# A change to a kernel

A Trainium2 kernel in raw Bass. Each change is traced through the code before it is run; then its result is given, and at the end why.

## The inputs

From the reference program:

~~~python
kernel_name = 'mk_macaron_d1_jaxref_r4_01ad4f'
~~~

The reference program's inputs, by name, type and shape:

~~~text
L0_attn_hidden_states: float32 [2, 2048, 256]
L0_attn_Wq: float32 [512, 256]
L0_attn_bq: float32 [512]
L0_attn_Wk: float32 [512, 256]
L0_attn_bk: float32 [512]
L0_attn_Wv: float32 [512, 256]
L0_attn_bv: float32 [512]
L0_attn_Wo: float32 [256, 512]
L0_attn_bo: float32 [256]
L0_ffn_w_gate: float32 [704, 256]
L0_ffn_w_up: float32 [704, 256]
L0_ffn_w_down: float32 [256, 704]
~~~

## The kernel

This version passes the check below. Parts that the changes do not touch are left out, as marked.

~~~python
from contextlib import ExitStack
import numpy as np
import concourse.bass as bass
from concourse import mybir
F32 = mybir.dt.float32
F32R = mybir.dt.float32r
ALU = mybir.AluOpType
ACT = mybir.ActivationFunctionType
AX_X = mybir.AxisListType.X
P = 128
BLOCK = 16
SIX = 6.0
# ... lines 13 to 18 left out
def macaron_kernel(nc, x_in, wq, bq, wk, bk, wv, bv, wo, bo, w_gate, w_up, w_down, out):
    T, D = x_in.shape
    I = w_gate.shape[0]
    E = wq.shape[0]
    B = 2
    S = T // B
    NT = T // P
    NS = S // P
    KD = D // P
    KE = E // P
# ... lines 29 to 43 left out
    NL = D + 2
# ... lines 45 to 51 left out
    with ctx:
        def sb(name, shape, dt=F32, at=ctx):
            return at.enter_context(nc.sbuf_tensor(name, shape, dt))
# ... lines 55 to 66 left out
        nv = sb("nv", [P, KD, NL + D], F32R)
        bqk = sb("bqk", [P, KD])
        rk_row = sb("rk_row", [P, D])
# ... lines 70 to 83 left out
        c_neg = sb("c_neg", [P, ZB])
        ffn = ExitStack()
        z = sb("z", [P, Z], at=ffn)
        y = sb("y", [P, Z], at=ffn)
        yabs_sb = sb("yabs_sb", [P, Z], at=ffn)
        rounded = sb("rounded", [P, Z], at=ffn)
        grid = sb("grid", [P, Z], at=ffn)
        zq = sb("zq", [P, Z + HR], at=ffn)
        amax = sb("amax", [P, ZB], at=ffn)
        s_up = sb("s_up", [P, ZB], at=ffn)
        s_inv = sb("s_inv", [P, ZB], at=ffn)
        s_neg = sb("s_neg", [P, 2, ZB], at=ffn)
        T_hi = sb("T_hi", [P, 2, HK + 1 + KD, P], F32R, at=ffn)
        T_lo = sb("T_lo", [P, 2, HK + KD, P], F32R, at=ffn)
        silu = sb("silu", [P, I], at=ffn)
        down = sb("down", [P, 2, D], at=ffn)
        wq_s = sb("wq_s", [P, KE, D], at=ffn)
# ... lines 101 to 107 stand in the diff
        xjunk = sb("xjunk", [P, 4, D], at=ffn)
        wraw = sb("wraw", [P, NW * I], at=ffn)
        wy = sb("wy", [P, 2, I], at=ffn)
        wrnd = sb("wrnd", [P, I], at=ffn)
        wgrid = sb("wgrid", [P, 2, I], at=ffn)
        wst = sb("wst", [P, KD, P], at=ffn)
        wsm = sb("wsm", [P, 4, NW * HB], at=ffn)
        wk_s = sb("wk_s", [P, KE, D + 2], at=ffn)
        wv_s = sb("wv_s", [P, KE, D], at=ffn)
        wo_s = sb("wo_s", [P, KD, E], at=ffn)
        wv_d = sb("wv_d", [P, KE, D], at=ffn)
        ffn.close()
        att = ExitStack()
        k_hi = sb("k_hi", [P, KD, S], F32R, at=att)
        k_lo = sb("k_lo", [P, KD, S], F32R, at=att)
        q_hi = sb("q_hi", [P, KD, QT * P], F32R, at=att)
        q_lo = sb("q_lo", [P, KD, QT * P], F32R, at=att)
# ... lines 125 to 145 left out
        bank5 = ps("bank5", [P, 5, 512])
# ... lines 147 to 153 left out
        yabs = flat5[:, 3 * 512:3 * 512 + Z]
        dn = bank_b[:, 0:D]
        dn_last = bank4[:, 1, 0:D]
        wabs = (flat5[:, 3 * 512:3 * 512 + I], bank2[:].rearrange("p a n -> p (a n)")[:, 0:I])
        m_bank = bank4[:, 2, :]
        woT_bank = (bank_b[:], bank2[:, 0, :])
        nv_bank = bank_b[:]
        rk_sum, bv_sum = bank4[:, 2, 0:D], bank4[:, 2, D:2 * D]
        row_bank = bank5[0:1, 4, 512 - (D + 1):512]
        bq_sum = bank2[:, 0, 0:1 + KD]
        bq_row = xjunk[0:1].rearrange("p a d -> p (a d)")[:, 0:D + 1]
        ident_set, ident_done, half_set, neg_set = (sem("ident_set"), sem("ident_done"), sem("half_set"),
                                                    sem("neg_set"))
        gate_in, mixed_in, up_in, wd_in = sem("gate_in"), sem("mixed_in"), sem("up_in"), sem("wd_in")
        qk_in, wv_in, wo_in, b_in = sem("qk_in"), sem("wv_in"), sem("wo_in"), sem("b_in")
        x_parts = ((0, 4), (4, 8), (8, 16), (16, 24), (24, 32))
        x_in_s = [sem(f"x_in{n}") for n in range(len(x_parts))]
# ... lines 171 to 177 stand in the diff
        total_done, nmean_done, stats_done = sem("total_done"), sem("nmean_done"), sem("stats_done")
        var_eps, rstd_done, nmr_done = sem("var_eps"), sem("rstd_done"), sem("nmr_done")
        gu_done, silu_done, gu_read, xn_done = sem("gu_done"), sem("silu_done"), sem("gu_read"), sem("xn_done")
        gate_done = sem("gate_done")
        amax_done, up_done, inv_done = sem("amax_done"), sem("up_done"), sem("inv_done")
        neg_done = sem("neg_done")
        y_done, yx_done, abs_done = sem("y_done"), sem("yx_done"), sem("abs_done")
        rnd_done, grid_done, zq_done = sem("rnd_done"), sem("grid_done"), sem("zq_done")
        T_done, hi_done, sub_done, lo_done = sem("T_done"), sem("hi_done"), sem("sub_done"), sem("lo_done")
        vector_lo, late_hi, late_lo = sem("vector_lo"), sem("late_hi"), sem("late_lo")
        dn_done, down_done, x_new, x_last = sem("dn_done"), sem("down_done"), sem("x_new"), sem("x_last")
        o_eps, o_rstd, o_nmr = sem("o_eps"), sem("o_rstd"), sem("o_nmr")
        xk_done, xk2_done, kT_done, khi_done, klo_done = (sem("xk_done"), sem("xk2_done"), sem("kT_done"),
                                                          sem("khi_done"), sem("klo_done"))
        r_done, r_std, rb_done = sem("r_done"), sem("r_std"), sem("rb_done")
        xt_done, xvhi_done, xvlo_done, ones_set = sem("xt_done"), sem("xvhi_done"), sem("xvlo_done"), sem("ones_set")
        last_set, half_done, ahi_done, alo_done = sem("last_set"), sem("half_done"), sem("ahi_done"), sem("alo_done")
# ... lines 195 to 208 left out
        def spread(ap, n):
            return ap.unsqueeze(2).to_broadcast([P, n, BLOCK])
# ... lines 211 to 316 left out
        def _(sp):
            rows = x_in.rearrange("(t p) d -> p t d", p=P)
            def load_x(n):
                t = slice(*x_parts[n])
                sp.dma_start(x[:, t, :], rows[:, t, :]).then_inc(x_in_s[n], 16)
# ... lines 322 to 335 left out
            for n, b in enumerate((bq, bk, bv)):
                sp.dma_start(b3[:, n, :], b.rearrange("(p j) -> p j", p=P)).then_inc(b_in, 16)
# ... lines 338 to 341 left out
            sp.dma_start(bo_row[:], bo.rearrange("(a d) -> a d", a=1).to_broadcast([P, D])).then_inc(b_in, 16)
# ... lines 343 to 353 left out
        def _(pool):
# ... lines 355 to 360 left out
            def inverse_std(n):
                t = slice(QT * n, QT * (n + 1))
                pool.wait_ge(stats_done, NT + QT * (n + 1))
                nc.gpsimd.tensor_tensor(out=var[:, t], in0=var[:, t], in1=eps_all[:, t],
                                        op=ALU.add).then_inc(var_eps, 1)
# ... lines 366 to 369 left out
                nc.gpsimd.tensor_tensor(out=nmr[:, t], in0=nmean[:, t], in1=rstd[:, t],
                                        op=ALU.mult).then_inc(nmr_done, 1)
            pool.wait_ge(half_set, 2)
            def group_std(g):
                q = slice(4 * g, 4 * g + 4)
                if g != 2:
                    pool.wait_ge(x_var, input_variances(4 * g + 3))
                    nc.gpsimd.tensor_tensor(out=var[:, q], in0=var[:, q], in1=eps_all[:, q],
                                            op=ALU.add).then_inc(x_eps, 1)
# ... lines 379 to 384 left out
                nc.gpsimd.tensor_tensor(out=nmr[:, q], in0=nmean[:, q], in1=rstd[:, q],
                                        op=ALU.mult).then_inc(g_nmr, 1)
            def output_std(g):
                q = slice(4 * g, 4 * g + 4)
                pool.wait_ge(stats_done, 4 * (g + 1))
                nc.gpsimd.tensor_tensor(out=var[:, q], in0=var[:, q], in1=eps_all[:, q],
                                        op=ALU.add).then_inc(o_eps, 1)
# ... lines 392 to 395 left out
                nc.gpsimd.tensor_tensor(out=nmr[:, q], in0=nmean[:, q], in1=rstd[:, q],
                                        op=ALU.mult).then_inc(o_nmr, 1)
            def weight_q(i):
# ... lines 399 to 401 left out
                last = nc.gpsimd.tensor_tensor(out=blocks(wraw[:, c]), in0=blocks(wgrid[:, i % 2, :]),
                                               in1=spread(wsm[:, 2, i * HB:(i + 1) * HB], HB), op=ALU.mult)
                if i >= 4:
                    for half in range(2):
                        last = nc.gpsimd.tensor_tensor(
                            out=blocks(wst[:, i - 4, half * HR:(half + 1) * HR]),
                            in0=blocks(wgrid[:, i % 2, HK * P:I]),
                            in1=spread(wsm[:, 2, i * HB + HK * P // BLOCK:(i + 1) * HB], HR // BLOCK), op=ALU.mult)
                last.then_inc(wc["q"], 1)
            def weight_y(i):
                pool.wait_ge(wc["inv"], SCALED[i])
                if i >= 2:
                    pool.wait_ge(wc["abs"], i - 1)
                    pool.wait_ge(wc["rnd"], i - 1)
                nc.gpsimd.tensor_tensor(out=blocks(wy[:, i % 2, :]), in0=blocks(wraw[:, i * I:(i + 1) * I]),
                                        in1=spread(wsm[:, 3, i * HB:(i + 1) * HB], HB),
                                        op=ALU.mult).then_inc(wc["y_pool"], 1)
            def bias_column():
                pool.wait_ge(b_in, 16 * 4)
# ... lines 421 to 429 stand in the diff
                                        op=ALU.subtract).then_inc(aw["wv_d"], 1)
            def output_bias():
                pool.wait_ge(aw["rows_s"], 2)
                nc.gpsimd.tensor_tensor(out=bias_row[:], in0=bias_row[:], in1=bo_row[:],
                                        op=ALU.add).then_inc(aw["bias"], 1)
            def ffn_step(f):
                def residual(t, par):
                    pool.wait_ge(down_done, (NT - 1) * f + t + 1)
                    nc.gpsimd.tensor_tensor(out=x[:, t, :], in0=x[:, t, :], in1=down[:, par, :],
                                            op=ALU.add).then_inc(x_new, 1)
                def negative_scales(k, par):
                    pool.wait_ge(amax_done, number(f, k))
                    pool.wait_ge(zq_done, number(f, k) - 2)
                    nc.gpsimd.tensor_scalar(out=s_neg[:, par, :], in0=amax[:], scalar1=TINY * SIX, scalar2=-1.0 / SIX,
                                            op0=ALU.max, op1=ALU.mult).then_inc(neg_done, 1)
                def scaled_by_pool(k):
                    lo = 0 if whole(f, k) else I
                    pool.wait_ge(inv_done, number(f, k))
                    pool.wait_ge(rnd_done, number(f, k) - 1)
                    nc.gpsimd.tensor_tensor(out=blocks(y[:, lo:Z]), in0=blocks(z[:, lo:Z]),
                                            in1=spread(s_inv[:, lo // BLOCK:ZB], (Z - lo) // BLOCK),
                                            op=ALU.mult).then_inc(yx_done, 1)
                def quantised(k, par):
# ... lines 453 to 462 left out
                    for lo, hi, to in pieces:
                        nb = (hi - lo) // BLOCK
                        last = nc.gpsimd.tensor_tensor(out=blocks(zq[:, to:to + hi - lo]), in0=blocks(grid[:, lo:hi]),
                                                       in1=spread(s_neg[:, par, lo // BLOCK:hi // BLOCK], nb),
                                                       op=ALU.mult)
                    last.then_inc(zq_done, 1)
                def step(c, par):
                    if whole(f, c + 2):
                        pool.wait_ge(inv_done, number(f, c + 2))
                        negative_scales(c + 2, par)
                    if hidden(c - 1) and c < NT:
                        residual(c - 1, 1 - par)
                    if hidden(c + 2) and ahead(c + 2):
                        scaled_by_pool(c + 2)
                    if chain(c + 1) and not late(c + 1):
                        quantised(c + 1, 1 - par)
                    if f == 0 and c >= 0 and c % 4 == 0 and c // 4 + 2 < NT // 4:
                        group_std(c // 4 + 2)
# ... lines 481 to 486 stand in the diff
            weight_y(0)
            weight_y(1)
            weight_y(2)
            weight_q(0)
            weight_q(1)
            group_std(0)
            weight_q(2)
            weight_q(3)
            bias_column()
            first_ffn(-5, 1)
            broadcast_biases()
            value_weights_less_last()
            first_ffn(-4, 0)
            pool.wait_ge(wc["y"], 2)
            weight_y(5)
            group_std(1)
            first_ffn(-3, 1)
# ... lines 504 to 508 left out
            pool.wait_ge(aw["bias"], 1)
# ... lines 510 to 513 left out
            def add_bias(t):
# ... lines 515 to 520 left out
                nc.gpsimd.tensor_tensor(out=x[:, t, :], in0=x[:, t, :], in1=bias_row[:],
                                        op=ALU.add).then_inc(xb_done, 1)
            def keys_normalised(g):
# ... lines 524 to 528 left out
                for a in range(4):
                    t = NS + 4 * g + a
                    nc.gpsimd.tensor_scalar(out=xn[:, a, :], in0=x[:, t, :], scalar1=nmean[:, t:t + 1],
                                            scalar2=rstd[:, t:t + 1], op0=ALU.add,
                                            op1=ALU.mult).then_inc(xk2_done, 1)
# ... lines 534 to 538 left out
            def sum_inputs_normalised(g):
# ... lines 540 to 543 left out
                for a in range(4):
                    t = NS + 4 * g + a
                    nc.gpsimd.tensor_scalar(out=xt[:, 4 * (g % 2) + a, :], in0=x[:, t, :], scalar1=nmean[:, t:t + 1],
                                            scalar2=rstd[:, t:t + 1], op0=ALU.add,
                                            op1=ALU.mult).then_inc(xt_done, 1)
# ... lines 549 to 600 left out
        def _(dve):
# ... lines 602 to 605 left out
            def group_statistics(g):
# ... lines 607 to 612 left out
                nc.vector.tensor_scalar(out=nmean[:, q], in0=mv[:, q, 0], scalar1=-1.0, scalar2=None,
                                        op0=ALU.mult).then_inc(g_stats, 1)
                nc.vector.tensor_scalar(out=var[:, q], in0=mv[:, q, 1], scalar1=EPS, scalar2=None,
                                        op0=ALU.add).then_inc(g_stats, 1)
# ... lines 617 to 619 left out
            def weight_scales(n, first, last):
# ... lines 621 to 624 left out
                nc.vector.tensor_scalar(out=wsm[:, 1, c], in0=wsm[:, 0, c], scalar1=TINY * SIX, scalar2=INV_SIX_UP,
                                        op0=ALU.max, op1=ALU.mult).then_inc(wc["up"], 1)
                nc.vector.tensor_scalar(out=wsm[:, 2, c], in0=wsm[:, 0, c], scalar1=TINY * SIX, scalar2=-1.0 / SIX,
                                        op0=ALU.max, op1=ALU.mult).then_inc(wc["neg"], 1)
# ... lines 629 to 631 left out
            def weight_y(i):
# ... lines 633 to 635 left out
                nc.vector.tensor_tensor(out=blocks(wy[:, i % 2, :]), in0=blocks(wraw[:, i * I:(i + 1) * I]),
                                        in1=spread(wsm[:, 3, i * HB:(i + 1) * HB], HB),
                                        op=ALU.mult).then_inc(wc["y"], 1)
            def weight_grid(i):
# ... lines 640 to 645 left out
                nc.vector.scalar_tensor_tensor(out=wrnd[:], in0=wabs_i, scalar=ROUND, in1=wy[:, i % 2, :],
                                               op0=ALU.max, op1=ALU.add).then_inc(wc["rnd"], 1)
# ... lines 648 to 652 left out
            def row_term(t):
                if t:
                    dve.wait_ge(r_done, t)
                nc.vector.scalar_tensor_tensor(out=st_junk[:, 1, :], in0=x[:, t, :], scalar=nmean[:, t:t + 1],
                                               in1=rk_row[:], op0=ALU.add, op1=ALU.mult,
                                               accum_out=r_all[:, t:t + 1]).then_inc(r_done, 1)
            def row_terms_whole(n):
                t = slice(QT * n, QT * (n + 1))
                dve.wait_ge(r_done, QT * (n + 1))
                nc.vector.tensor_tensor(out=r_all[:, t], in0=r_all[:, t], in1=rstd[:, t],
                                        op=ALU.mult).then_inc(r_std, 1)
                dve.wait_ge(r_std, n + 1)
                nc.vector.tensor_scalar(out=r_all[:, t], in0=r_all[:, t], scalar1=r0[:], scalar2=None,
                                        op0=ALU.add).then_inc(rb_done, 1)
            def ffn_step(f):
                def product(t):
                    dve.wait_ge(silu_done, NT * f + t + 1)
                    dve.wait_ge(gu_done, NT * f + t + 1)
                    if t and whole(f, t - 1):
                        wait_scaled(dve, f, t - 1)
                    nc.vector.tensor_tensor(out=z[:, 0:I], in0=gu[:, I:G], in1=silu[:],
                                            op=ALU.mult).then_inc(gu_read, 1)
                def scales(k, par):
# ... lines 676 to 686 left out
                    nc.vector.scalar_tensor_tensor(out=s_up[:, n], in0=amax[:, n], scalar=TINY * SIX,
                                                   in1=c_up[:, n], op0=ALU.max, op1=ALU.mult).then_inc(up_done, 1)
                    if not whole(f, k):
                        if f or between(k, 2 - LEAD, NT - 1):
                            dve.wait_ge(zq_done, number(f, k) - 2)
                        nc.vector.scalar_tensor_tensor(out=s_neg[:, par, n], in0=amax[:, n], scalar=TINY * SIX,
                                                       in1=c_neg[:, n], op0=ALU.max, op1=ALU.mult)
# ... lines 694 to 697 left out
                def to_grid(k):
# ... lines 699 to 703 left out
                    nc.vector.scalar_tensor_tensor(out=rounded[:, lo:hi], in0=abs_k, scalar=ROUND,
                                                   in1=y_k[:, lo:hi], op0=ALU.max,
                                                   op1=ALU.add).then_inc(rnd_done, 1)
# ... lines 707 to 712 left out
                def scaled(k):
                    lo, hi = part(k)
                    dve.wait_ge(inv_done, number(f, k))
                    if lo == I:
                        nc.vector.tensor_tensor(out=blocks(y[:, I:Z]), in0=blocks(z[:, I:Z]),
                                                in1=spread(s_inv[:, HB:ZB], D // BLOCK),
                                                op=ALU.mult).then_inc(yx_done, 1)
                    else:
                        nc.vector.tensor_tensor(out=blocks((z if last(k) else y)[:, 0:I]), in0=blocks(z[:, 0:I]),
                                                in1=spread(s_inv[:, 0:HB], HB),
                                                op=ALU.mult).then_inc(y_done, 1)
# ... lines 724 to 774 left out
                def quantised_late(k, par):
                    dve.wait_ge(grid_done, number(f, k))
                    dve.wait_ge(T_done, number(f, k - 1))
                    nc.vector.tensor_tensor(out=blocks(zq[:, 0:I]), in0=blocks(grid[:, 0:I]),
                                            in1=spread(s_neg[:, par, 0:HB], HB), op=ALU.mult)
                    nc.vector.tensor_tensor(out=blocks(zq[:, I:I + HR]), in0=blocks(grid[:, I - HR:I]),
                                            in1=spread(s_neg[:, par, HB - HR // BLOCK:HB], HR // BLOCK),
                                            op=ALU.mult).then_inc(zq_done, 1)
                def residual_last():
                    dve.wait_ge(dn_done, NT * (f + 1))
                    nc.vector.scalar_tensor_tensor(out=x[:, NT - 1, :], in0=dn_last, scalar=0.5, in1=x[:, NT - 1, :],
                                                   op0=ALU.mult, op1=ALU.add).then_inc(x_last, 1)
                def step(c, par):
                    blocks_of(c, par)
                    if hidden(c + 3):
                        product(c + 3)
# ... lines 791 to 799 left out
                return step, blocks_of, product, residual_last, scales, to_grid, scaled, lower
# ... lines 801 to 829 left out
            def queries_lower(n, e):
                dve.wait_ge(qhi_done, KD * n + e + 1)
                nc.vector.scalar_tensor_tensor(out=q_lo[:, e, :], in0=query_bank(n, e), scalar=bqk[:, e:e + 1],
                                               in1=q_hi[:, e, :].bitcast(F32), op0=ALU.add,
# ... lines 834 to 862 left out
            def shift_of(n):
# ... lines 864 to 866 left out
                nc.vector.tensor_tensor(out=mr[:], in0=m2[:], in1=r, op=ALU.add).then_inc(mr_done, 1)
# ... lines 868 to 879 left out
            def new_x(n, a):
                t = QT * n + a
                dve.wait_ge(ri_done, t + 1)
                nc.vector.scalar_tensor_tensor(out=x[:, t, :], in0=out_bank(n, a)[:, 0:D], scalar=rinv[:, a:a + 1],
                                               in1=x[:, t, :], op0=ALU.mult, op1=ALU.add).then_inc(x_att, 1)
# ... lines 885 to 890 left out
                for a in which[1:]:
                    inverse_sum(n, a)
                    new_x(n, a - 1)
                new_x(n, which[-1])
            def keys_normalised(g):
                dve.wait_ge(o_nmr, NG + g + 1)
                dve.wait_ge(kT_done, NG + g)
                for a in range(2 if g == NG - 1 else 4):
                    t = NS + 4 * g + a
                    nc.vector.tensor_scalar(out=xn[:, a, :], in0=x[:, t, :], scalar1=nmean[:, t:t + 1],
                                            scalar2=rstd[:, t:t + 1], op0=ALU.add,
                                            op1=ALU.mult).then_inc(xk2_done, 1)
            dve.wait_ge(dn_done, NT - 1)
            keys_lower(0, 0)
            first_residual_last()
            dve.wait_ge(aw["bq_s"], 2)
            queries_lower(0, 0)
# ... lines 908 to 914 stand in the diff
            keys_lower(0, 2)
            keys_lower(0, 3)
            for c in range(1, CH):
                running_top(0, c)
            for n in range(1, NQ):
                if n == HQ:
                    maximum(n - 1)
                    shift_of(n - 1)
                    keys_lower(1, 0)
                    shifted(n - 1, 0)
                    shifted(n - 1, 1)
                    sums_lower(n - 2, 0)
                    shifted(n - 1, 2)
                    sums_lower(n - 2, 1)
                    shifted(n - 1, 3)
                    queries_lower(n, 0)
                    queries_lower(n, 1)
# ... lines 932 to 1040 left out
        def _(act):
# ... lines 1042 to 1044 left out
            nc.scalar.activation(neg_ident[:], ident[:], ACT.Copy, scale=-1.0).then_inc(neg_set, 1)
            nc.scalar.activation(nv[:, KD - 1, D:NL], ident[:, P - 2:P], ACT.Copy).then_inc(last_set, 1)
            def upper_group(n):
                _, hi_dst, lo_dst, _ = groups[n]
                act.wait_ge(wc["T"], n + 1)
                nc.scalar.activation(hi_dst, group_bank(n, hi_dst), ACT.Copy).then_inc(wc["hi"], 1)
            def lower_group(n):
                _, hi_dst, lo_dst, _ = groups[n]
                act.wait_ge(wc["sub"], n + 1)
                nc.scalar.activation(lo_dst, group_bank(n, hi_dst), ACT.Copy).then_inc(wc["lo"], 1)
# ... lines 1055 to 1068 left out
            def minus_means(g):
                q = slice(4 * g, 4 * g + 4)
                act.wait_ge(x_tot, 4 * (g + 1))
                nc.scalar.activation(nmean[:, q], total[:, q], ACT.Copy, scale=-1.0 / D)
                nc.scalar.activation(nmean_s[:, q], total[:, q], ACT.Copy, scale=-1.0 / D / ROOT).then_inc(x_nm, 1)
            def x_variances(first, last):
                act.wait_ge(x_nm, first // 4 + 1)
                for t in range(first, last):
                    nc.scalar.activation(xjunk[:, t % 4, :], x[:, t, :], ACT.Square, scale=1.0 / ROOT,
                                         bias=nmean_s[:, t:t + 1], accum_out=var[:, t:t + 1]).then_inc(x_var, 1)
            def m_upper():
                act.wait_ge(aw["m"], 1)
                nc.scalar.activation(m_hi[:].rearrange("p a d -> p (a d)"), m_bank, ACT.Copy).then_inc(aw["m_hi"], 1)
            def m_lower():
                act.wait_ge(aw["m_sub"], 1)
                nc.scalar.activation(m_lo[:].rearrange("p a d -> p (a d)"), m_bank, ACT.Copy).then_inc(aw["m_lo"], 1)
            def query_row():
                act.wait_ge(aw["row"], 1)
                act.wait_ge(x_var, 8)
                act.wait_ge(wc["grid"], NW)
                nc.scalar.activation(bq_row, row_bank, ACT.Copy).then_inc(aw["row_s"], 1)
            def query_bias():
                act.wait_ge(aw["bq"], 1)
                nc.scalar.activation(r0[:], bq_sum[:, 0:1], ACT.Copy).then_inc(aw["bq_s"], 1)
                nc.scalar.activation(bqk[:], bq_sum[:, 1:1 + KD], ACT.Copy).then_inc(aw["bq_s"], 1)
            def woT_out(n):
                act.wait_ge(aw["woT"], n + 1)
                nc.scalar.activation(woT[:, 2 * n:2 * n + 2, :].rearrange("p a d -> p (a d)"), woT_bank[n],
                                     ACT.Copy).then_inc(aw["woT_s"], 1)
            def nv_upper():
                act.wait_ge(aw["nv"], KD)
                nc.scalar.activation(nv[:, :, 0:D], nv_bank.rearrange("p (a d) -> p a d", d=D),
                                     ACT.Copy).then_inc(aw["nv_hi"], 1)
            def nv_lower():
# ... lines 1103 to 1111 stand in the diff
                    act.wait_ge(x_in_s[t // 8 + 1], 16)
                act.wait_ge(x_var, input_variances(t) - 1)
                nc.scalar.activation(xjunk[:, 2, :], x[:, t, :], ACT.Identity,
                                     accum_out=total[:, t:t + 1]).then_inc(x_tot, 1)
            def minus_input_mean(t):
                act.wait_ge(x_tot, input_variances(t))
                nc.scalar.activation(nmean[:, t:t + 1], total[:, t:t + 1], ACT.Copy, scale=-1.0 / D)
                nc.scalar.activation(nmean_s[:, t:t + 1], total[:, t:t + 1], ACT.Copy,
                                     scale=-1.0 / D / ROOT).then_inc(x_nm, 1)
            def input_variance(t):
                act.wait_ge(x_nm, 2 + t - 11)
                nc.scalar.activation(xjunk[:, 3, :], x[:, t, :], ACT.Square, scale=1.0 / ROOT,
                                     bias=nmean_s[:, t:t + 1], accum_out=var[:, t:t + 1]).then_inc(x_var, 1)
            def mean_of(t, n):
                if n:
                    act.wait_ge(stats_done, n)
                nc.scalar.activation(st_junk[:, 0, :], x[:, t, :], ACT.Identity,
                                     accum_out=total[:, bass.ds(t, 1)]).then_inc(total_done, 1)
            def minus_mean(t, n):
                act.wait_ge(total_done, n + 1)
                nc.scalar.activation(nmean[:, bass.ds(t, 1)], total[:, bass.ds(t, 1)], ACT.Copy, scale=-1.0 / D)
                nc.scalar.activation(nmean_s[:, bass.ds(t, 1)], total[:, bass.ds(t, 1)], ACT.Copy,
                                     scale=-1.0 / D / ROOT).then_inc(nmean_done, 1)
            def variance_of(t, n):
                act.wait_ge(nmean_done, n + 1)
                nc.scalar.activation(st_junk[:, 0, :], x[:, t, :], ACT.Square, scale=1.0 / ROOT,
                                     bias=nmean_s[:, bass.ds(t, 1)],
# ... lines 1139 to 1143 left out
            def keys_upper(b, g):
# ... lines 1145 to 1147 left out
                nc.scalar.activation(k_hi[:, :, g * 512:(g + 1) * 512], keys_bank(b, g),
                                     ACT.Copy).then_inc(khi_done, 1)
            def keys_normalised(t):
                act.wait_ge(o_nmr, t // 4 + 1)
                nc.scalar.activation(keys_input(0, t // 4, t % 4), x[:, t, :], ACT.Identity, scale=rstd[:, t:t + 1],
                                     bias=nmr[:, t:t + 1]).then_inc(xk_done, 1)
            def keys_normalised_rest():
                act.wait_ge(o_nmr, 2 * NG)
                act.wait_ge(kT_done, 2 * NG - 1)
                for a in (2, 3):
                    t = NT - 4 + a
                    nc.scalar.activation(keys_input(1, NG - 1, a), x[:, t, :], ACT.Identity, scale=rstd[:, t:t + 1],
                                         bias=nmr[:, t:t + 1]).then_inc(xk2_done, 1)
            def sums_upper(m, kd):
# ... lines 1162 to 1168 left out
                nc.scalar.activation(sums_hi(m, kd), sum_bank[:, kd, :], ACT.Copy).then_inc(ahi_done, 1)
            def sums_rest(m, kd):
                act.wait_ge(asub_done, kd + 1)
                nc.scalar.activation(sums_lo(m, kd), sum_bank[:, kd, :], ACT.Copy).then_inc(alo_done, 1)
# ... lines 1173 to 1175 left out
            def ffn_step(f):
# ... lines 1177 to 1190 left out
                def down_out(t, par):
# ... lines 1192 to 1194 left out
                    nc.scalar.activation(down[:, par, :], dn, ACT.Copy, scale=0.5).then_inc(down_done, 1)
                def bank_of(k):
                    return T_bank(k).rearrange("p a (n t) -> p (a n) t", t=P)
                def chain_upper(k, par):
# ... lines 1199 to 1201 left out
                    nc.scalar.activation(T_hi[:, par, t, :], bank[:, t, :], ACT.Copy).then_inc(hi_done, 1)
                def late_upper(k, par):
                    bank = bank_of(k)
                    act.wait_ge(T_done, number(f, k))
                    nc.scalar.activation(T_hi[:, par, 0:4, :], bank[:, 0:4, :], ACT.Copy).then_inc(late_hi, 1)
                    nc.scalar.activation(T_hi[:, par, 4:8:3, :], bank[:, 4:8:3, :], ACT.Copy).then_inc(hi_done, 1)
                def chain_rest(k, par):
# ... lines 1209 to 1211 left out
                    last = nc.scalar.activation(T_lo[:, par, t, :], bank[:, t, :], ACT.Copy)
                    if hidden(k):
                        last = nc.scalar.activation(T_hi[HR:P, par, HK + KD, :], bank[HR:P, HK + KD, :], ACT.Copy)
# ... lines 1215 to 1220 left out
                def normalise(t):
# ... lines 1222 to 1227 left out
                    nc.scalar.activation(z[:, I:Z], x[:, t, :], ACT.Identity, scale=rstd[:, bass.ds(t, 1)],
                                         bias=nmr[:, bass.ds(t, 1)]).then_inc(xn_done, 1)
# ... lines 1230 to 1347 left out
            def queries_upper(n):
                if n:
                    act.wait_ge(s_done, CH * n)
                for e in range(KD):
                    act.wait_ge(q_done, KD * n + e + 1)
                    nc.scalar.activation(q_hi[:, e, :], query_bank(n, e), ACT.Identity, bias=bqk[:, e:e + 1],
                                         scale=1.0).then_inc(qhi_done, 1)
            def sum_inputs_upper(b, g):
# ... lines 1356 to 1362 left out
                nc.scalar.activation(xv[:, 4 * g:4 * g + 4, 0:D - 1], of[:, :, 0:D - 1], ACT.Copy).then_inc(xvhi_done, 1)
            def evacuate(n, c):
# ... lines 1365 to 1370 left out
                if n % HQ != 1 and n >= 2 and c == 2:
                    act.wait_ge(proj_done, QT * (n - 1))
                if n == HQ and c == 12:
                    act.wait_ge(proj_done, QT * n)
                if n == HQ + 1 and c == 0:
                    act.wait_ge(xvlo_done, 2 * NG)
                nc.scalar.activation(score_buf(n, c), score_bank(c), ACT.Copy).then_inc(evac_done, 1)
            def exponential(n, c):
                act.wait_ge(diff_done, CH * n + c + 1)
                p = score_buf(n, c)
                nc.scalar.activation(p, p, ACT.Exp, scale=SCALE).then_inc(exp_done, 1)
            def p_upper(n, c):
                g = CH * n + c
                act.wait_ge(exp_done, g + 1)
                if g >= PR:
                    act.wait_ge(pv_done, g - PR + 1)
                else:
# ... lines 1388 to 1401 stand in the diff
            evacuate(0, 0)
            keys_upper(0, 2)
            evacuate(0, 1)
            keys_upper(0, 3)
            evacuate(0, 2)
            for g in range(1, NG):
                sum_inputs_upper(0, g)
                evacuate(0, g + 2)
            for c in range(NG + 2, CH):
                evacuate(0, c)
            for n in range(1, NQ):
                if n == HQ:
                    keys_upper(1, 0)
                    for c in range(2):
                        exponential(n - 1, c)
                        sums_upper(n - 2, c)
                        p_upper(n - 1, c)
# ... lines 1419 to 1538 left out
        def _(pe):
            def transpose(dst, src):
                return nc.tensor.transpose(dst, src, ident[:])
            def transpose_to(dst, src, first):
                return nc.tensor.matmul(dst, lhsT=src, rhs=ident[:], is_transpose=True, start=first, stop=True,
                                        skip_group_check=True)
            pe.wait_ge(ident_done, 1)
            def product(dst, left, right, first=True):
                for j in range(KE):
                    last = nc.tensor.matmul(dst, lhsT=left[:, j, :], rhs=right[:, j, :],
                                            start=first and j == 0, stop=j == KE - 1, skip_group_check=True)
                return last
            def key_query_product():
                pe.wait_ge(qk_in, 16 * 2)
                product(m_bank[:, 0:D], wq_s[:, :, 0:P], wk_s[:, :, 0:D])
            def key_query_rest(j):
                last = nc.tensor.matmul(m_bank[:, D:2 * D], lhsT=wq_s[:, j, P:2 * P], rhs=wk_s[:, j, 0:D],
                                        start=False, stop=j == KE - 1, skip_group_check=True)
                if j == KE - 1:
                    last.then_inc(aw["m"], 1)
            def key_query_lower():
                pe.wait_ge(aw["m_hi"], 1)
                nc.tensor.matmul(m_bank, lhsT=neg_ident[:], rhs=m_hi[:].rearrange("p a d -> p (a d)"), start=False,
                                 stop=True, skip_group_check=True).then_inc(aw["m_sub"], 1)
            def query_row(j):
                if j == 0:
                    pe.wait_ge(aw["bk"], 1)
                last = nc.tensor.matmul(row_bank, lhsT=b3[:, 0, j:j + 1], rhs=wk_s[:, j, 0:D + 1], start=j == 0,
                                        stop=j == KE - 1, skip_group_check=True)
                if j == KE - 1:
                    last.then_inc(aw["row"], 1)
            def query_bias():
                pe.wait_ge(aw["row_s"], 1)
                one = ident[0:1, 0:1]
                cols = [bq_row[:, D:D + 1].to_broadcast([1, P])] + [bq_row[:, e * P:(e + 1) * P] for e in range(KD)]
                for n, col in enumerate(cols):
                    last = nc.tensor.matmul(bq_sum[:, n:n + 1], lhsT=col, rhs=one, start=n == 0, stop=True,
                                            skip_group_check=True)
                last.then_inc(aw["bq"], 1)
            def transpose_wo(n):
                pe.wait_ge(wo_in, 16)
                for j in (2 * n, 2 * n + 1):
                    for ft in range(KD):
                        last = transpose(woT_bank[n][:, (j % 2) * D + ft * P:(j % 2) * D + (ft + 1) * P],
                                         wo_s[:, ft, :].rearrange("f (p j) -> f j p", j=KE)[:, j, :])
                last.then_inc(aw["woT"], 1)
            def value_output_product(dt):
                if dt == 0:
                    pe.wait_ge(aw["woT_s"], 2)
                    pe.wait_ge(aw["wv_d"], 1)
                product(nv_bank[:, dt * D:(dt + 1) * D], wv_d[:, :, dt * P:(dt + 1) * P], woT,
                        dt == 0).then_inc(aw["nv"], 1)
            def value_output_lower():
                pe.wait_ge(aw["nv_hi"], 1)
                nc.tensor.matmul(nv_bank.rearrange("p (a d) -> p a d", d=D), lhsT=neg_ident[:], rhs=nv[:, :, 0:D],
                                 start=False, stop=True, skip_group_check=True).then_inc(aw["nv_sub"], 1)
            def key_bias_row():
# ... lines 1596 to 1602 stand in the diff
                nc.tensor.matmul(group_bank(n, hi_dst), lhsT=neg_ident[:], rhs=hi_dst, start=False, stop=True,
                                 skip_group_check=True).then_inc(wc["sub"], 1)
            def keep_running(n):
                for _ in range(n):
                    nc.tensor.matmul(bank5[:, 3, :], lhsT=neg_ident[:], rhs=groups[0][1], start=True, stop=True)
            def transpose_group(n):
                srcs, hi_dst, _, pieces = groups[n]
                pe.wait_ge(wc["q"], pieces)
                if n < G1:
                    if n >= 3:
                        pe.wait_ge(wc["lo"], n - 2)
                elif n == G1:
                    pe.wait_ge(aw["nv_lo"], 1)
                elif n == G1 + 1:
                    pe.wait_ge(aw["bq_s"], 2)
                elif n == G1 + 2:
                    pe.wait_ge(wc["lo"], n - 1)
                to = group_bank(n, hi_dst)
# ... lines 1621 to 1658 left out
            def chain_lower(f, c, par):
                pe.wait_ge(hi_done, number(f, c))
                if hidden(c):
                    for bank in range(2):
                        last = nc.tensor.matmul(bank2[:, bank, :], lhsT=neg_ident[:],
                                                rhs=T_hi[:, par, 4 * bank:4 * bank + 4, :],
                                                start=False, stop=True, skip_group_check=True)
                else:
                    last = nc.tensor.matmul(bank2[:, 1, P:3 * P], lhsT=neg_ident[:],
                                            rhs=T_hi[:, par, HK:HK + KD, :],
                                            start=False, stop=True, skip_group_check=True)
                last.then_inc(sub_done, 1)
            def sums_subtracted(m, kd):
                pe.wait_ge(ahi_done, KD * m + kd + 1)
                nc.tensor.matmul(sum_bank[:, kd, :], lhsT=neg_ident[:], rhs=sums_hi(m, kd), start=False, stop=True,
                                 skip_group_check=True).then_inc(asub_done, 1)
            def project(m, *which):
# ... lines 1676 to 1680 left out
                for a in which:
# ... lines 1682 to 1688 left out
                    for i, (part, kd, lo, hi) in enumerate(terms):
                        last = nc.tensor.matmul(out_bank(m, a)[:, 0:hi - lo], lhsT=part(m, kd)[:, q],
                                                rhs=nv[:, kd, lo:hi], start=i == 0, stop=i == len(terms) - 1,
                                                skip_group_check=True)
# ... lines 1693 to 1855 left out
            def scores(n, c):
                pe.wait_ge(qlo_done, KD * n + 1 if c == 0 else KD * (n + 1))
                pe.wait_ge(klo_done, NG + NG if n >= HQ else c // 4 + 1)
                if c == 1 and n and n != HQ:
                    pe.wait_ge(m_done, n)
                if c >= 2:
                    pe.wait_ge(evac_done, CH * n + c - 1)
                if c >= 3 and n:
                    pe.wait_ge(top_done, tops(n, c - 2))
                t = slice(c * P, (c + 1) * P)
                terms = [(kk, q, kd) for kd in range(KD)
                         for kk, q in ((k_hi, q_hi), (k_hi, q_lo), (k_lo, q_hi))]
                for i, (kk, q, kd) in enumerate(terms):
                    if c == 0 and i == 3:
                        pe.wait_ge(qlo_done, KD * (n + 1))
                    last = nc.tensor.matmul(score_bank(c), lhsT=kk[:, kd, t], rhs=q[:, kd, :],
                                            start=i == 0, stop=i == len(terms) - 1)
                last.then_inc(s_done, 1)
# ... lines 1874 to 1878 left out
            def spread_shift(n):
# ... lines 1880 to 1884 left out
                for a in range(QT):
                    last = transpose_to(shift_bank[:, a * P:(a + 1) * P],
                                        shift[:, a:a + 1].to_broadcast([P, P]), a == 0)
                last.then_inc(spread_done, 1)
            def weighted_half(n, c, kd, *parts):
                cols = slice(kd * P, (kd + 1) * P)
                for first in parts:
                    of, p = ((cols, upper_buf(n, c)), (slice(D + kd * P, D + (kd + 1) * P), upper_buf(n, c)),
                             (cols, lower_buf(n, c)))[first]
                    last = nc.tensor.matmul(sum_bank[:, kd, :], lhsT=xv[:, c, of], rhs=p,
                                            start=c == 0 and first == 0, stop=c == CH - 1 and first == 2,
                                            skip_group_check=True)
# ... lines 1897 to 1911 left out
                    if c == 0 and n:
                        pe.wait_ge(alo_done, KD * (n - 1) + kd + 1)
                    weighted_half(n, c, kd, 0, 1)
                pe.wait_ge(plo_done, CH * n + c + 1)
                for kd in range(KD):
                    weighted_half(n, c, kd, 2)
            def weighted_pair(n):
                for c in (CH - 2, CH - 1):
                    wait_weighted(n, c)
                    pe.wait_ge(plo_done, CH * n + c + 1)
                    weighted_half(n, c, 0, 0, 1, 2)
                for c in (CH - 2, CH - 1):
                    weighted_half(n, c, 1, 0, 1, 2)
            def weighted_last(n):
                wait_weighted(n, CH - 1)
                pe.wait_ge(plo_done, CH * (n + 1))
                for kd in range(KD):
# ... lines 1929 to 1939 stand in the diff
                scores(0, c)
            queries(1, 0)
            transpose_top(0)
            queries(1, 1)
            spread_shift(0)
            for n in range(1, NQ):
                if n == HQ:
                    project(n - 2, 0, 1)
                    for g, last_c in ((1, 3), (2, 6), (3, 8)):
                        pe.wait_ge(klo_done, NG + g)
                        pe.wait_ge(qlo_done, KD * (n + 1))
                        transpose_keys(1, g)
                        for c in range({1: 0, 2: 3, 3: 6}[g], last_c):
                            weighted_sum(n - 1, c)
                            if c == 0:
                                project(n - 2, 2, 3)
                    for c in range(7):
                        scores(n, c)
                        weighted_sum(n - 1, c + 8)
                    scores(n, 7)
                    weighted_last(n - 1)
                    scores(n, 8)
                    project(n - 1, 0, 1)
                    scores(n, 9)
                    project(n - 1, 2, 3)
                    for c in range(10, CH):
                        scores(n, c)
# ... lines 1967 to 1973 left out
                for c in range(CH):
                    scores(n, c)
# ... lines 1976 to 2067 left out
~~~

## The check

Each version is built for the chip and then run in the instruction-level simulator with its race detector on. The run must end, and the outputs must be finite and agree with the reference within bounds. A version can fail by a data race, a semaphore race, a deadlock, NaN or inf, wrong values, a read of memory that it has not written, or a refusal by the build. The simulator fills memory that was never written with NaN and refuses most reads of bytes that still belong to an earlier tile. The race detector takes semaphore waits and drains, with what follows from them, as order. Queue order serves between TensorE's matmuls and transposes, except in the row-tile case below; on another engine it does not order a compute instruction's write after an earlier compute instruction's read, whatever the distance. It also counts as data races, when nothing orders them, two engines on one PSUM bank and 32-partition quadrant, reads included; two matmuls from different row tiles of one tiling mode into one bank and quadrant; and two Pool instructions in which different Q7 cores both read or both write the same 16 partitions, the cores being counted from each operand's start partition. A wait on an engine's compute instruction covers its earlier compute instructions. Most reads of SBUF or PSUM bytes last written under another tensor's name are refused, padding included.

## Change 1, to the kernel above

~~~diff
--- before.py
+++ after.py
@@ -101,7 +101,7 @@
         woT = sb("woT", [P, KE, D], at=ffn)
         b3 = sb("b3", [P, 3, KE], at=ffn)
         bkB = sb("bkB", [P, KE, P], at=ffn)
-        bvB = sb("bvB", [P, KE, P], at=ffn)
+        ones = sb("ones", [P, P], at=ffn)
         bo_row = sb("bo_row", [P, D], at=ffn)
         mv = sb("mv", [P, NT, 2], at=ffn)
         stats = sb("stats", [P, NT, 6], at=ffn)
@@ -171,7 +171,8 @@
         wc = {k: sem("w_" + k) for k in ("amax", "up", "neg", "inv", "y", "y_pool", "abs", "rnd", "grid", "q", "T", "hi",
                                          "sub", "lo")}
         aw = {k: sem("aw_" + k) for k in ("bcast", "bk", "row", "row_s", "woT", "woT_s", "m", "m_hi", "m_sub", "m_lo", "nv", "nv_hi",
-                                          "nv_sub", "nv_lo", "bq", "bq_s", "rows", "rows_s", "bias", "wv_d")}
+                                          "nv_sub", "nv_lo", "bq", "bq_s", "rows", "rows_s", "bias", "wv_d", "bv_mul",
+                                          "bv_add", "bv_sum", "ones")}
         x_tot, x_nm, x_var, x_eps = sem("x_tot"), sem("x_nm"), sem("x_var"), sem("x_eps")
         stat_set, mv_done, g_stats, g_rstd, g_nmr = (sem("stat_set"), sem("mv_done"), sem("g_stats"),
                                                      sem("g_rstd"), sem("g_nmr"))
@@ -421,9 +422,19 @@
                 pool.wait_ge(aw["m"], 1)
                 nc.gpsimd.tensor_copy(wk_s[:, :, D], b3[:, 1, :]).then_inc(aw["bk"], 1)
             def broadcast_biases():
-                nc.gpsimd.tensor_copy(bkB[:], b3[:, 1, :].unsqueeze(2).to_broadcast([P, KE, P]))
-                nc.gpsimd.tensor_copy(bvB[:],
-                                      b3[:, 2, :].unsqueeze(2).to_broadcast([P, KE, P])).then_inc(aw["bcast"], 1)
+                nc.gpsimd.memset(ones[:], 1.0).then_inc(aw["ones"], 1)
+                nc.gpsimd.tensor_copy(bkB[:],
+                                      b3[:, 1, :].unsqueeze(2).to_broadcast([P, KE, P])).then_inc(aw["bcast"], 1)
+            def value_bias_sums():
+                pool.wait_ge(aw["nv"], KD)
+                nc.gpsimd.tensor_tensor(out=woT[:], in0=woT[:], in1=b3[:, 2, :].unsqueeze(2).to_broadcast([P, KE, D]),
+                                        op=ALU.mult).then_inc(aw["bv_mul"], 1)
+                pool.wait_ge(aw["bv_mul"], 1)
+                nc.gpsimd.tensor_tensor(out=woT[:, 0:2, :], in0=woT[:, 0:2, :], in1=woT[:, 2:4, :],
+                                        op=ALU.add).then_inc(aw["bv_add"], 1)
+                pool.wait_ge(aw["bv_add"], 1)
+                nc.gpsimd.tensor_tensor(out=woT[:, 0, :], in0=woT[:, 0, :], in1=woT[:, 1, :],
+                                        op=ALU.add).then_inc(aw["bv_sum"], 1)
             def value_weights_less_last():
                 pool.wait_ge(wv_in, 16)
                 nc.gpsimd.tensor_tensor(out=wv_d[:], in0=wv_s[:], in1=wv_s[:, :, D - 1:D].to_broadcast([P, KE, D]),
@@ -481,6 +492,7 @@
                     if f == 0 and c % 4 == 1 and 5 <= c < NT:
                         output_std((c - 5) // 4)
                     if f == 0 and c == NT:
+                        value_bias_sums()
                         output_bias()
                 return step
             first_ffn, second_ffn = ffn_step(0), ffn_step(1)
@@ -908,7 +920,7 @@
             queries_lower(0, 1)
             keys_lower(0, 1)
             dve.wait_ge(x_new, NT - 1)
-            dve.wait_ge(aw["rows_s"], 2)
+            dve.wait_ge(aw["rows_s"], 1)
             for t in range(QT):
                 row_term(t)
             row_terms_whole(0)
@@ -1103,9 +1115,11 @@
                 act.wait_ge(aw["nv_sub"], 1)
                 nc.scalar.activation(nv[:, :, NL:], nv_bank.rearrange("p (a d) -> p a d", d=D),
                                      ACT.Copy).then_inc(aw["nv_lo"], 1)
-            def bias_rows():
+            def key_bias_out():
+                act.wait_ge(aw["rows"], 1)
+                nc.scalar.activation(rk_row[:], rk_sum, ACT.Copy).then_inc(aw["rows_s"], 1)
+            def value_bias_out():
                 act.wait_ge(aw["rows"], 2)
-                nc.scalar.activation(rk_row[:], rk_sum, ACT.Copy).then_inc(aw["rows_s"], 1)
                 nc.scalar.activation(bias_row[:], bv_sum, ACT.Copy).then_inc(aw["rows_s"], 1)
             def input_sum(t):
                 if t % 8 == 0 or t == 12:
@@ -1388,14 +1402,15 @@
                     act.wait_ge(kT_done, NG)
                     act.wait_ge(xvlo_done, NG)
                 nc.scalar.activation(upper_buf(n, c), score_buf(n, c), ACT.Copy).then_inc(phi_done, 1)
+            key_bias_out()
             act.wait_ge(aw["bq_s"], 2)
             queries_upper(0)
             keys_upper(0, 1)
             for edge, value in ((D, 1.0), (2 * D, 0.0)):
                 nc.scalar.activation(xv[:, :, edge - 1:edge], mhalf[:, 0:NS].unsqueeze(2), ACT.Copy,
                                      scale=-2.0 * value).then_inc(ones_set, 1)
-            bias_rows()
             sum_inputs_upper(0, 0)
+            value_bias_out()
             act.wait_ge(x_new, NT - 1)
             act.wait_ge(x_last, 1)
             act.wait_ge(aw["bias"], 1)
@@ -1596,7 +1611,11 @@
                 pe.wait_ge(aw["bcast"], 1)
                 product(rk_sum, bkB, wq_s).then_inc(aw["rows"], 1)
             def value_bias_row():
-                product(bv_sum, bvB, woT, False).then_inc(aw["rows"], 1)
+                pe.wait_ge(aw["ones"], 1)
+                pe.wait_ge(aw["bv_sum"], 1)
+                pe.wait_ge(aw["rows_s"], 1)
+                nc.tensor.matmul(bv_sum, lhsT=ones[:], rhs=woT[:, 0, :], start=False, stop=True,
+                                 skip_group_check=True).then_inc(aw["rows"], 1)
             def weight_lower(n):
                 _, hi_dst, _, _ = groups[n]
                 pe.wait_ge(wc["hi"], n + 1)
@@ -1929,11 +1948,11 @@
                     weighted_half(n, CH - 1, kd, 0, 1, 2)
             queries(0)
             transpose_keys(0, 1)
+            scores(0, 0)
             value_bias_row()
-            scores(0, 0)
+            scores(0, 1)
             pe.wait_ge(aw["rows_s"], 2)
             transpose_keys(0, 2)
-            scores(0, 1)
             pe.wait_ge(klo_done, 2)
             transpose_keys(0, 3)
             for c in range(2, CH):
~~~

### Trace

1. Hunks in order.
 - SBUF: `bvB` [P,KE,P] becomes `ones` [P,P], in the ffn stack.
 - Semaphores: `aw` gains `bv_mul`, `bv_add`, `bv_sum`, `ones`.
 - Pool: `broadcast_biases` sets `ones` and fills `bkB`; the new `value_bias_sums` rewrites `woT` in place.
 - Pool `step`: at f == 0, c == NT, `value_bias_sums()` runs before `output_bias()`.
 - DVE: the wait before `row_term` drops from `rows_s` 2 to 1.
 - ACT: `bias_rows` splits into `key_bias_out` (rows 1) and `value_bias_out` (rows 2). The first moves ahead of the `bq_s` wait, the second after `sum_inputs_upper(0, 0)`.
 - PE: `value_bias_row` becomes one matmul of `ones` with `woT[:, 0, :]`, under three waits.
 - PE order: `scores(0, 0)`, `value_bias_row()`, `scores(0, 1)`, then the `rows_s` 2 wait.

2. Arithmetic. KE is 4: `woT_out` fills slices 0:2 and 2:4. The old row was the sum over j and p of bv[p,j]·woT[p,j,:], the same on every output partition. The new code multiplies `woT` by `b3[:, 2, :]`, adds slices 2:4 into 0:2, then 1 into 0, and contracts partitions with ones. `ones` [128,128] against [128,256] gives [128,256], the shape of `bank4[:, 2, D:2 * D]`. All are F32; only the order of addition changes, so the value is the same up to rounding.

3. Who wrote `woT`, `b3` and `ones` before their reads? ACT writes `woT`. PE waits `woT_s` 2 before `value_output_product`, whose KD products raise `nv`, and Pool waits `nv` at KD. That orders the in-place multiply after both the ACT writes and the PE reads. `b3` comes by DMA, and Pool's `bias_column` waits `b_in` 16*4 before `broadcast_biases`. `ones` is written by the memset, which PE waits for. The names match their writers.

4. Neighbours on Pool. Each of the three operations reads what the one before wrote; `pool.wait_ge(aw["bv_mul"], 1)` and `pool.wait_ge(aw["bv_add"], 1)` stand between them. The Trainium skill says consecutive Pool instructions are no barrier between Q7 cores. Here every operand starts at partition 0, so each core keeps its own 16 partitions, and the waits give the order as well. In the adds, output and first input are the same bytes; the second input is disjoint. No operand is in PSUM.

5. Does the shorter `ones` move a live tensor under an attention tensor? bvB was 4·128·4 = 2048 bytes; `ones` is 512. `bo_row`, 1024 bytes, now sits at old-bvB offset +512 to +1536, inside bytes bvB held until PE read them. Later ffn tensors move down 1536 bytes. `woT` keeps its address. Could `xv` lie over these? Before the change, the `ones_set` writes to every chunk of `xv` had no order with PE's reads of `woT` and `bvB`, and a touching stride would have been a race. The wide attention writes by `evacuate(0, 0)` follow `act.wait_ge(aw["bias"], 1)`, hence follow `bo_row`'s read and, through `rows_s` 2, the matmul. The declarations on lines 125 to 145 are left out, so the full map cannot be drawn.

6. Does DVE lose an order by waiting only for 1? `row_term` reads `rk_row`, which the first ACT increment covers. `bias_row` is read by Pool: `output_bias` still waits 2. The other DVE work, `keys_lower` and `running_top`, takes no input from `bias_row`.

7. Semaphore counts. `rows` gets 1 from `key_bias_row` and 2 from `value_bias_row`, both PE. `rows_s` gets 1 then 2, both ACT in one queue. A wait for 1 cannot be met by the second increment ahead of the first, since `value_bias_row` itself waits `rows_s` 1. No semaphore race follows.

8. Is there a cycle? Pool c == NT needs `nv`, long done. Then PE's matmul needs `ones`, `bv_sum` and `rows_s` 1. ACT's `key_bias_out` needs only `rows` 1; the call of `key_bias_row` is on left-out lines but precedes `queries(0)`. `value_bias_out` needs `rows` 2, and Pool's `output_bias` then needs `rows_s` 2. ACT's `sum_inputs_upper(0, 0)` now stands ahead; its waits are left out. For batch 0 the inputs printed are ACT's own `keys_normalised`; the printed Pool normaliser handles only t = NS + 4g + a. PE reaches the matmul after `scores(0, 0)`, which needs `qlo_done` and `klo_done` 1; DVE raises these before its `rows_s` wait. No printed edge closes a loop.

9. The bias bank. `rk_sum` and `bv_sum` are columns 0:256 and 256:512 of bank4 slot 2. ACT reads `rk_sum` in `key_bias_out`; would the matmul write the same bank meanwhile? `pe.wait_ge(aw["rows_s"], 1)` in `value_bias_row` orders it after that read. `start=False` lands on columns whose bits the start of `key_bias_row`'s product cleared over the whole 2 KiB bank, so it overwrites. `scores(0, 0)` now lies between, but before the change it ran after `value_bias_row` with no `rows_s` wait while ACT was still to read, so its bank must differ.

10. `scores(0, 1)` now precedes `pe.wait_ge(aw["rows_s"], 2)`. If `score_bank(1)` were bank4 slot 2, PE would overwrite `bv_sum` beside ACT's read. `score_bank` is left out. The wait stands directly before `transpose_keys(0, 2)`, which fits a key bank as the guarded one. For c = 1 the score code needs `qlo_done` 2 and `klo_done` 1, both given; `evac_done` starts at c = 2. This stays the one open question, without a printed line showing a conflict.

11. Weighing. Data flow, values, counts and Pool ordering close on printed lines. The riskiest new access is the `bv_sum` matmul beside ACT's read of `rk_sum`, closed by the `rows_s` 1 wait. The leftover risk is a bank race at the moved `scores(0, 1)`. The forecast is a pass.

Verdict before the run: it passes the check (chance of passing: 72 in 100).

### Result

The version passed the check. It also gave the right result on a Trainium2 chip.

## Why change 1 passed

A near version failed with a data race:

~~~text
PsumBankConflict: PSUM bank conflict (core 0): PE WRITE(bank5) and the earlier Activation READ(bank5) both use PSUM bank 2, partitions 0-31, and nothing orders them: the earlier instruction is Activation instruction #463 and engine PE is only synchronized with Activation instructions through #459.
Prior Instruction I-5412 : ACT Activation wait:S[aw_rows]>=1 out=[dt.float32@rk_row_set:[[256, 128], [1, 256]]] in=[dt.float32@bank5_set+1024:[[2560, 128], [1, 256]], 0, 1, 0] func=ActivationFunctionType.Copy  update:S[aw_rows_s]++1
[cut]
~~~

From that version to this one:

~~~diff
--- before.py
+++ after.py
@@ -1403,4 +1403,5 @@
                     act.wait_ge(xvlo_done, NG)
                 nc.scalar.activation(upper_buf(n, c), score_buf(n, c), ACT.Copy).then_inc(phi_done, 1)
+            key_bias_out()
             act.wait_ge(aw["bq_s"], 2)
             queries_upper(0)
@@ -1409,5 +1410,4 @@
                 nc.scalar.activation(xv[:, :, edge - 1:edge], mhalf[:, 0:NS].unsqueeze(2), ACT.Copy,
                                      scale=-2.0 * value).then_inc(ones_set, 1)
-            key_bias_out()
             sum_inputs_upper(0, 0)
             value_bias_out()
@@ -1614,4 +1614,5 @@
                 pe.wait_ge(aw["ones"], 1)
                 pe.wait_ge(aw["bv_sum"], 1)
+                pe.wait_ge(aw["rows_s"], 1)
                 nc.tensor.matmul(bv_sum, lhsT=ones[:], rhs=woT[:, 0, :], start=False, stop=True,
                                  skip_group_check=True).then_inc(aw["rows"], 1)
~~~

The rule comes from the check's text and is repeated by the message: a PE write and an ACT read on one PSUM bank and 32-partition quadrant must be ordered, even at disjoint columns. `rk_sum` and `bv_sum` are two column ranges of `bank4[:, 2, ...]`, so they share a bank. The change splits the copies: ACT must read `rk_sum` in `key_bias_out` before PE writes `bv_sum`, because that write now comes late, after Pool's sums.

The line that states this order directly is `pe.wait_ge(aw["rows_s"], 1)` in `value_bias_row`; only `key_bias_out` can supply the first increment. The near version lacks that line and calls `key_bias_out()` after the `ones_set` copies. Its message names that copy, the one writing `rk_row`, as the earlier ACT read at `bank5_set+1024`, slot 2 of rows of 2560, with PE synchronized only through #459 and not #463. The message does not print the PE instruction; the `bv_sum` matmul is the likely one.

The wait supplies the order by itself. Calling `key_bias_out()` ahead of `queries_upper(0)` appears to supply it too: PE reaches the matmul after `scores(0, 0)`, which waits for `qlo_done`, `queries_lower` waits for `qhi_done`, and ACT raises `qhi_done` after that copy. Neither change was run alone. In the kernel before the change, ACT copied both rows only after `rows` reached 2, after the PE write, and PE waited for `rows_s` 2 further on.

The trace in hindsight. Step 9 decided it: it asked whether the matmul could write the bank during ACT's read of `rk_sum`, and closed that with the `rows_s` 1 wait, the very line absent from the near version. Step 10's doubt about `score_bank(1)` rested on left-out lines; the pass shows no conflict there in the simulator, and the chip's result was right. Step 8 guessed where `key_bias_row` is called and took the waits of `sum_inputs_upper(0, 0)` as harmless; the run ended, so no cycle exists. Step 5's overlap map and step 6's remark on `running_top` also rested on left-out lines; the run reported no race or foreign read there.

To carry over. When one copy-out of a PSUM bank is split in two and the matmul for the second half is moved later, check that this matmul waits for the first half's copy, since disjoint columns of one bank still conflict.
